# A change to a kernel

A Trainium2 kernel in raw Bass. Each change is traced through the code before it is run; then its result is given, and at the end why.

## The inputs

From the reference program:

~~~python
kernel_name = 'mk_seq_postln_d1_jaxref_r8_5803a8'
~~~

The reference program's inputs, by name, type and shape:

~~~text
L0_attn_x: float32 [16, 512, 128]
L0_attn_wg_w: float32 [128, 128]
L0_attn_wg_b: float32 [128]
L0_attn_wq_w: float32 [128, 128]
L0_attn_wq_b: float32 [128]
L0_attn_wk_w: float32 [128, 128]
L0_attn_wk_b: float32 [128]
L0_attn_wv_w: float32 [128, 128]
L0_attn_wv_b: float32 [128]
L0_attn_out_w: float32 [128, 128]
L0_attn_out_b: float32 [128]
L0_ffn_gate_w: float32 [16, 128]
L0_ffn_Wg: float32 [16, 512, 128]
L0_ffn_Wu: float32 [16, 512, 128]
L0_ffn_Wd: float32 [16, 128, 512]
L0_ffn_Sg: float32 [256, 128]
L0_ffn_Su: float32 [256, 128]
L0_ffn_Sd: float32 [128, 256]
~~~

## The kernel

This version passes the check below. Parts that the changes do not touch are left out, as marked.

~~~python
from contextlib import ExitStack
import numpy as np
import concourse.bass as bass
from concourse import mybir
F32 = mybir.dt.float32
F32R = mybir.dt.float32r
F16 = mybir.dt.float16
U16 = mybir.dt.uint16
I32 = mybir.dt.int32
ACT = mybir.ActivationFunctionType
ALU = mybir.AluOpType
AX = mybir.AxisListType
P = 128
D = 128
HEADS = 16
HD = D // HEADS
NB = 16
SEQ = 512
TPB = SEQ // P
T = NB * SEQ
NT = T // P
E = 16
CAP = 2 * T // E
ST = CAP // P
HALF = CAP // 2
HT = ST // 2
I = 512
IC = I // P
SC = 2
ROW = D + E
NC = NT // 8
LN_EPS = 1e-5
WEIGHTS_AT = (0, 4, 6)
LAG = 2
FT = 8
NG = NT // FT
FG = 4
# ... lines 38 to 52 left out
def program(nc, x, xT, wq, wkvg, wo, bcols, brow, bv, bo, consts, iota, gateT, wsgu, wsd, wgu, wd, out):
    with ExitStack() as ctx:
        def sb(name, shape, dt=F32):
            return ctx.enter_context(nc.sbuf_tensor(name, shape, dt))
# ... lines 57 to 60 left out
                def carve(shape, dt=F32):
                    n = int(np.prod(shape[1:]))
                    assert at[0] + n <= size
                    part = whole[:, at[0]:at[0] + n]
                    at[0] += n
                    if dt != F32:
                        part = part.bitcast(dt)
                    dims = "abcd"[:len(shape) - 1]
                    sizes = dict(zip(dims, shape[1:]))
                    return part.rearrange(f"p ({' '.join(dims)}) -> p {' '.join(dims)}", **sizes)
                return carve
            return layout
        def sem(name):
            return ctx.enter_context(nc.semaphore(name))
        def wait(eng, s, v):
            if not (isinstance(v, int) and v <= 0):
                eng.wait_ge(s, v)
        def wait_apart(eng, s, v):
            wait(eng, s, v)
            if not isinstance(v, int):
                eng.sem_inc(s_apart, 1)
        def landed(i, par, ndma=1):
            return 16 * ndma * (i // 2 + 1) if isinstance(i, int) else (i - par) * (8 * ndma) + 16 * ndma
        def live(b, n=NB):
            return not isinstance(b, int) or 0 <= b < n
        def sweep(eng, step, lag, peel=4, first=0, stop=NB):
            for i in range(first, peel):
                step(i, i % 2)
            with eng.Fori(peel // 2, stop // 2) as j:
                step(j * 2, 0)
                step(j * 2 + 1, 1)
            for i in range(stop, stop + lag):
                step(i, i % 2)
        rows = nc.dram_tensor("rows", [T, ROW], F32, kind="Internal").ap()
        acc = nc.dram_tensor("acc", [T, D], F32, kind="Internal").ap()
# ... lines 96 to 102 left out
        same_expert = cst[:, C_SAME:C_SAME + P]
# ... lines 104 to 136 left out
        mv = at([P, 2, TPB, 2])
        veps, rstd = at([P, 2, TPB]), at([P, 2, TPB])
        LG = sb("LG", [P, NT, E])
        S = sb("S", [P, 8, NT // 8, E])
        SE = sb("SE", [P, CAP])
        stat = sb("stat", [P, 3, NT])
        top = sb("top", [P, CAP], U16)
        rest = sb("rest", [P, CAP], U16)
        junk = sb("junk", [P, CAP], F16)
        cnt, cand, step, quota, thrf = (sb(n, [P, 1]) for n in ("cnt", "cand", "step", "quota", "thrf"))
        bit = sb("bit", [P, 2])
        thr_top, thr_rest, thr = (sb(n, [P, 1], I32) for n in ("thr_top", "thr_rest", "thr"))
        tiecnt = sb("tiecnt", [P, 2])
        need, tieoff = sb("need", [P, 1]), sb("tieoff", [P, 1])
        gtm, eqm, tiesel, sel = (sb(n, [P, CAP], F16) for n in ("gtm", "eqm", "tiesel", "sel"))
        rank = sb("rank", [P, CAP])
        M = sb("M", [P, E, NT])
        G = sb("G", [P, E, NT])
        gprev, nsel, base = (sb(n, [P, E]) for n in ("gprev", "nsel", "base"))
        off = sb("off", [P, E + 1])
        C16 = sb("C16", [P, E, NT], F16)
        tab = sb("tab", [P, E, NT + 1], F16)
        U = sb("U", [P, CAP], F16)
# ... lines 160 to 177 left out
        with nc.sbuf_tensor("X1", [P, NT, D], F32) as X1, nc.sbuf_tensor("X1T", [P, T], F32) as X1T:
# ... lines 179 to 184 left out
        bank = [ctx.enter_context(nc.psum_tensor(f"bank{n}", [P, 512], F32)) for n in range(6)]
        wide = ctx.enter_context(nc.psum_tensor("wide", [P, 2, 512], F32))
        psK, psV, psG, psQ, psN, psOT = bank
        psYT, psKB = wide[:, 0, :], wide[:, 1, :]
        ND = D + HEADS
        kb_kv, kb_nd, kb_lg = psKB[:, 0:D + 1], psKB[:, ND:2 * ND], psKB[:, 2 * ND:2 * ND + TPB * E]
        psN3 = psN[:, 0:(TPB - 1) * ND].rearrange("p (t n) -> p t n", n=ND)
        psSG, psSU, psSO, psTOT = bank[0:2], bank[2:4], bank[4], bank[5]
        psX, psGG, psUU = bank[0:2], bank[2:4], bank[4:6]
        psXT = psGG
        s_apart, s_pool0, s_dve0, s_bhi, s_blo, s_qb = (sem(n) for n in ("s_apart", "s_pool0", "s_dve0", "s_bhi", "s_blo", "s_qb"))
# ... lines 196 to 203 left out
        s_ops, s_r, s_bns, s_mv, s_veps, s_rstd, s_ln = (
            sem(n) for n in ("s_ops", "s_r", "s_bns", "s_mv", "s_veps", "s_rstd", "s_ln"))
        s_x1tps, s_x1Ts, s_lgps, s_lg, s_X1, s_X1T = (
            sem(n) for n in ("s_x1tps", "s_x1Ts", "s_lgps", "s_lg", "s_X1", "s_X1T"))
        s_row = [sem(f"s_row{n}") for n in range(2)]
        s_soft, s_exp, s_score_rows = sem("s_soft"), sem("s_exp"), sem("s_score_rows")
        s_sgps, s_sups, s_sops = sem("s_sgps"), sem("s_sups"), sem("s_sops")
        s_sgg, s_suc, s_hs, s_so, s_acc = (sem(n) for n in ("s_sgg", "s_suc", "s_hs", "s_so", "s_acc"))
        s_accst = [sem(f"s_accst{n}") for n in range(2)]
        s_sT, s_SE, s_cnt, s_tot, s_step, s_thr, s_cand, s_bit, s_top, s_quota = (
            sem(n) for n in ("s_sT", "s_SE", "s_cnt", "s_tot", "s_step", "s_thr", "s_cand", "s_bit", "s_top", "s_quota"))
        s_pick, s_pickps = sem("s_pick"), sem("s_pickps")
        s_U, s_cps, s_cmp, s_cntt, s_idx = (sem(n) for n in ("s_U", "s_cps", "s_cmp", "s_cntt", "s_idx"))
        s_wt = [sem(f"s_wt{n}") for n in range(2)]
        s_gath = [[sem(f"s_gath{n}{h}") for h in range(2)] for n in range(2)]
        s_scat = [sem(f"s_scat{n}") for n in range(2)]
        s_trps, s_xhi, s_xlo, s_whi, s_wlo, s_idxs, s_score, s_eoT, s_backps = (
            sem(n) for n in ("s_trps", "s_xhi", "s_xlo", "s_whi", "s_wlo", "s_idxs", "s_score", "s_eoT", "s_backps"))
        s_ggps, s_uups, s_gg, s_h, s_hhi, s_hlo, s_eops, s_eo = (
            sem(n) for n in ("s_ggps", "s_uups", "s_gg", "s_h", "s_hhi", "s_hlo", "s_eops", "s_eo"))
        s_fin = [sem(f"s_fin{n}") for n in range(FG)]
        s_fbns, s_fmv, s_fveps, s_frstd, s_fshift, s_flast, s_fln, s_out = (
            sem(n) for n in ("s_fbns", "s_fmv", "s_fveps", "s_frstd", "s_fshift", "s_flast", "s_fln", "s_out"))
        NPROJ, NATTN, NLATER = 3, 5, 3
        NPOOL0, NDVE0 = 5, 4
        NTOP, NREST = 14, 16
        SOFT = 5
        SPLIT = NC - 1
        NCOUNT = NTOP + 1 + NREST
        block = ctx.enter_context(nc.Block())
        @block.sync
        def _(sp):
            def attention(i, par):
                if live(i):
                    wait(sp, s_gps, i - 1)
                    sp.dma_start(xTb[:, par, :], xT[bass.ds(i, 1)].rearrange("o p n -> p (o n)")).then_inc(s_xT[par], 16)
                    wait(sp, s_xb, i - 1)
                    sp.dma_start(xt[:, par], x_tok[:, bass.ds(i * TPB, TPB), :]).then_inc(s_xt[par], 16)
                if isinstance(i, int) and i == 0:
                    for dst, src in ((cst[:, :], consts), (bv_s[:, :], bv), (bo_s[:, :, :], bo.unsqueeze(1).broadcast_to([P, TPB, D])),
                                     (wo_s[:, :], wo), (gateT_s[:, :], gateT)):
                        sp.dma_start(dst, src).then_inc(s_wattn, 16)
                    for dst, src in ((SE[:, :], iota), (wsgu_s[:, :, :], wsgu), (wsd_s[:, :, :], wsd)):
                        sp.dma_start(dst, src).then_inc(s_wlater, 16)
                if live(i - 2):
                    wait(sp, s_ln, i - 1)
                    sp.dma_start(rows_tok[:, bass.ds((i - 2) * TPB, TPB), 0:D], x1[:, par]).then_inc(s_row[par], 16)
            sp.dma_start(wkvg_s[:, :], wkvg).then_inc(s_wproj, 16)
            sweep(sp, attention, LAG)
            def weights(e, par):
                wait(sp, s_wlo, (e - 1) * 3)
                sp.dma_start(wgu_s[:, par], wgu[bass.ds(e, 1)].rearrange("o p g i -> p (o g) i")).then_inc(s_wt[par], 16)
                sp.dma_start(wd_s[:, par], wd[bass.ds(e, 1)].rearrange("o p c d -> p (o c) d")).then_inc(s_wt[par], 16)
# ... lines 257 to 263 left out
            for g in range(8):
                sp.dma_start(rows_tok.rearrange("p (c g) r -> p g c r", g=8)[:, g, :, D:ROW], S[:, g]).then_inc(s_score_rows, 16)
            def shared(i, par):
                b, q = i - 1, 1 - par
                if live(b):
                    wait(sp, s_acc, b + 1)
                    sp.dma_start(acc_tok[:, bass.ds(b * TPB, TPB), :], so[:, q]).then_inc(s_accst[q], 16)
# ... lines 271 to 274 left out
            def load(g, k):
                wait(sp, s_fbns, g - FG + 1)
                sp.dma_start(X1[:, bass.ds(g * FT, FT), :], acc_tok[:, bass.ds(g * FT, FT), :]).then_inc(s_fin[k], 16)
# ... lines 278 to 285 left out
                sp.dma_start(out_tok[:, bass.ds(g * FT, FT), :], X1[:, bass.ds(g * FT, FT), :]).then_inc(s_out, 16)
            sp.wait_ge(s_out, 16 * NG)
        @block.gpsimd
        def _(pool):
            pool.memset(v1[:, 0, :, D:D + 1], 1.0).then_inc(s_pool0, 1)
            pool.memset(v1[:, 1, :, D:D + 1], 1.0).then_inc(s_pool0, 1)
            pool.memset(neghalf[:, :], -0.5).then_inc(s_pool0, 1)
            pool.memset(gprev[:, :], 0.0).then_inc(s_pool0, 1)
            pool.memset(off[:, E:E + 1], 0.0).then_inc(s_pool0, 1)
            pool.wait_ge(s_pool0, NPOOL0)
            pool.wait_ge(s_wattn, 16 * NATTN)
            def attention(i, par):
                b, q = i - 1, 1 - par
                if live(i):
                    pool.wait_ge(s_xt[par], landed(i, par))
                    wait(pool, s_r, i - 1)
                    pool.tensor_tensor(xb[:, par], xt[:, par], bo_s[:, :, :], ALU.add).then_inc(s_xb, 1)
                if live(i - 2):
                    wait(pool, s_ln, i - 1)
                    pool.tensor_copy(X1[:, bass.ds((i - 2) * TPB, TPB), :], x1[:, par]).then_inc(s_X1, 1)
                if live(b):
                    wait_apart(pool, s_mv, b + 1)
                    pool.tensor_scalar(veps[:, q], mv[:, q, :, 1], LN_EPS, None, ALU.add).then_inc(s_veps, 1)
                    wait(pool, s_veps, b + 1)
                    pool.tensor_tensor(rstd[:, q], veps[:, q], neghalf[:, 0:TPB], ALU.pow).then_inc(s_rstd, 1)
            sweep(pool, attention, LAG)
            def shared(i, par):
                b, q = i - 1, 1 - par
                if live(i):
                    for c in range(SC):
                        wait(pool, s_suc, i * SC + c + 1)
                        wait(pool, s_sops, i - 1)
                        pool.tensor_tensor(hs[:, par, c], sgg[:, c], suc[:, c], ALU.mult).then_inc(s_hs, 1)
                if live(b):
                    wait(pool, s_so, b + 1)
                    pool.tensor_tensor(so[:, q], so[:, q], X1[:, bass.ds(b * TPB, TPB), :], ALU.add).then_inc(s_acc, 1)
            sweep(pool, shared, 1, stop=NB - 2)
            for par in range(2):
# ... lines 324 to 349 left out
            def final(g, p):
                wait(pool, s_flast, g - 1)
                wait(pool, s_fln, g - 1)
                wait_apart(pool, s_fmv, g + 1)
                pool.tensor_scalar(fveps[:, p], fmv[:, p, :, 1], LN_EPS, None, ALU.add).then_inc(s_fveps, 1)
                wait(pool, s_fveps, g + 1)
                pool.tensor_tensor(frstd[:, p], fveps[:, p], neghalf[:, :], ALU.pow).then_inc(s_frstd, 1)
# ... lines 357 to 374 left out
            def attention(i, par):
                b, q = i - 1, 1 - par
                if live(i):
                    wait(act, s_kps, i + 1)
                    wait(act, s_kf, i - 1)
                    act.activation(nk[:, par], psK[:, :].rearrange("p (t d) -> p t d", d=D), ACT.Relu, scale=-1.0).then_inc(s_nk, 1)
                    wait(act, s_nk, i + 1)
                    act.activation(nk[:, par], nk[:, par], ACT.Exp, scale=-1.0).then_inc(s_ek, 1)
                    wait(act, s_vps, i + 1)
                    wait(act, s_kbps, i - 1)
                    act.activation(v1[:, par, :, 0:D], psV[:, :].rearrange("p (t d) -> p t d", d=D), ACT.Copy).then_inc(s_v, 1)
                if live(i):
                    wait(act, s_qps, i + 1)
                    wait(act, s_qf, i - 1)
                    act.activation(nq[:, par], psQ[:, :], ACT.Relu, bias=nqbias[:, :], scale=-1.0).then_inc(s_nq, 1)
                    wait(act, s_nq, i + 1)
                    act.activation(nq[:, par], nq[:, par], ACT.Exp, scale=-1.0).then_inc(s_eq, 1)
                if live(i):
                    wait(act, s_gps, i + 1)
                    wait(act, s_y, i - 1)
                    act.activation(gate[:, par], psG[:, :].rearrange("p (t d) -> p t d", d=D), ACT.Tanh, scale=0.5).then_inc(s_gate, 1)
                if live(b):
                    wait(act, s_ytps, b + 1)
                    wait(act, s_ops, b - 1)
                    act.activation(yT[:, q], psYT, ACT.Copy).then_inc(s_yT, 1)
                if live(i - 2):
                    wait(act, s_x1tps, i - 1)
                    wait(act, s_lgps, i - 3)
                    wait(act, s_X1T, i - 3)
                    act.activation(x1Ts[:, par], psOT[:, :], ACT.Copy).then_inc(s_x1Ts, 1)
                if isinstance(i, int) and i == NB:
                    act.wait_ge(s_soft, 2)
                    act.activation(LG[:, 0:8 * SPLIT, :], LG[:, 0:8 * SPLIT, :], ACT.Exp).then_inc(s_exp, 1)
                    act.wait_ge(s_wlater, 16 * NLATER)
                    act.activation(iota16[:, :], SE[:, :], ACT.Copy).then_inc(s_iota, 1)
                if live(i - 2):
                    wait(act, s_lgps, i - 1)
                    act.activation(LG[:, bass.ds((i - 2) * TPB, TPB), :], kb_lg.rearrange("p (t e) -> p t e", e=E),
                                   ACT.Copy).then_inc(s_lg, 1)
                    act.activation(X1T[:, bass.ds((i - 2) * SEQ, SEQ)], x1Ts[:, par], ACT.Copy).then_inc(s_X1T, 1)
# ... lines 415 to 417 left out
            def shared(i, par):
                b, q = i - 1, 1 - par
                if live(i):
                    for c in range(SC):
                        wait(act, s_sgps, i * SC + c + 1)
                        wait(act, s_hs, (i - 1) * SC + c + 1)
                        act.activation(sgg[:, c], psSG[c][:, :], ACT.Gelu).then_inc(s_sgg, 1)
                        wait(act, s_sups, i * SC + c + 1)
                        act.activation(suc[:, c], psSU[c][:, :], ACT.Copy).then_inc(s_suc, 1)
                if isinstance(i, int) and i == 0:
                    act.wait_ge(s_sT, 1)
                    act.wait_ge(s_iota, 1)
                    act.activation(SE[:, :].rearrange("p (h n) -> p h n", h=2), wide[:, :, :], ACT.Copy).then_inc(s_SE, 1)
                if live(b):
                    wait(act, s_sops, b + 1)
                    if not (isinstance(b, int) and b < 2):
                        act.wait_ge(s_accst[q], landed(b - 2, q))
                    act.activation(so[:, q], psSO[:, :].rearrange("p (t d) -> p t d", d=D), ACT.Copy).then_inc(s_so, 1)
# ... lines 436 to 438 left out
                def high(k):
                    wait(act, s_h, b * 2 * IC + k + 1)
                    wait(act, s_eops, b * 2 - 1 + k // IC)
                    act.activation(hTh[:, k % IC, k // IC * HALF:(k // IC + 1) * HALF], hraw[:, k % 2], ACT.Copy).then_inc(s_hhi, 1)
# ... lines 443 to 470 left out
            def final(g, p, tiles=FT - 1):
                wait(act, s_fshift, g + 1)
                for a in range(tiles):
                    v = X1[:, bass.ds(g * FT + a, 1), :].rearrange("p o d -> p (o d)")
                    last = act.activation(v, v, ACT.Identity, bias=fshift[:, p, a:a + 1], scale=frstd[:, p, a:a + 1])
                last.then_inc(s_fln, 1)
# ... lines 477 to 482 left out
        def _(dve):
# ... lines 484 to 496 left out
            def less_maximum(c0, c1, n):
                some = slice(8 * c0, 8 * c1)
                dve.wait_ge(s_lg, 8 * c1 // TPB)
                dve.tensor_reduce(stat[:, 0, some], LG[:, some, :], AX.X, ALU.max).then_inc(s_soft, 1)
                dve.wait_ge(s_soft, n + 1)
                dve.tensor_tensor(LG[:, some, :], LG[:, some, :], stat[:, 0, some].unsqueeze(2).broadcast_to([P, 8 * (c1 - c0), E]),
                                  ALU.subtract).then_inc(s_soft, 1)
            def inverse_sum(c0, c1, n):
                some = slice(8 * c0, 8 * c1)
                dve.wait_ge(s_exp, n // SOFT + 1)
                dve.tensor_reduce(stat[:, 1, some], LG[:, some, :], AX.X, ALU.add).then_inc(s_soft, 1)
                dve.wait_ge(s_soft, n + 3)
                dve.reciprocal(stat[:, 2, some], stat[:, 1, some]).then_inc(s_soft, 1)
            def scores(c0, c1, n):
                dve.wait_ge(s_soft, n + 4)
                for g in range(8):
                    tiles = slice(8 * c0 + g, 8 * c1, 8)
                    last = dve.tensor_tensor(S[:, g, c0:c1], LG[:, tiles, :], stat[:, 2, tiles].unsqueeze(2).broadcast_to([P, c1 - c0, E]), ALU.mult)
                last.then_inc(s_soft, 1)
            def attention(i, par):
# ... lines 517 to 519 left out
                if live(b):
# ... lines 521 to 533 left out
                    wait(dve, s_ytps, b - 1)
                    dve.scalar_tensor_tensor(y[:, q], gate[:, q], 1.0, y1[:, q], ALU.add, ALU.mult).then_inc(s_y, 1)
                if live(i - 2):
                    wait(dve, s_rstd, i - 1)
# ... lines 538 to 545 left out
                if live(i):
                    wait(dve, s_ek, i + 1)
                    wait(dve, s_kbps, i - 1)
                    dve.scalar_tensor_tensor(kf[:, par], psK[:, :].rearrange("p (t d) -> p t d", d=D), 1.0, nk[:, par],
                                             ALU.add, ALU.max).then_inc(s_kf, 1)
                    wait(dve, s_eq, i + 1)
                    wait(dve, s_ndps, i - 1)
                    dve.scalar_tensor_tensor(qf[:, par], psQ[:, :], q1bias[:, :], nq[:, par], ALU.add, ALU.max).then_inc(s_qf, 1)
                    if isinstance(i, int) and i == 0:
                        dve.wait_ge(s_wattn, 16 * NATTN)
                        dve.tensor_tensor(bv_s[:, :], bv_s[:, :], headmask, ALU.mult).then_inc(s_bv, 1)
                    wait(dve, s_kbps, i + 1)
                    wait(dve, s_ndps, i - 1)
                    wait(dve, s_kvks, i)
                    dve.tensor_tensor(kvh[:, :], kb_kv[:, 0:D], headmask, ALU.mult).then_inc(s_kvh, 1)
                    dve.tensor_scalar(kvks[:, par, D:ND], headsel2, kb_kv[:, D:D + 1], None, ALU.mult)
                    dve.wait_ge(s_bv, 1)
                    wait(dve, s_kvh, i + 1)
                    dve.scalar_tensor_tensor(kvks[:, par, 0:D], bv_s[:, :], kb_kv[:, D:D + 1], kvh[:, :], ALU.mult, ALU.add).then_inc(s_kvks, 1)
                if live(b):
                    wait(dve, s_ops, b + 1)
# ... lines 567 to 570 left out
                    wait(dve, s_x1tps, b - 1)
                    dve.tensor_tensor(x1[:, q], psOT[:, :].rearrange("p (t d) -> p t d", t=TPB), xb[:, q], ALU.add).then_inc(s_r, 1)
                    wait(dve, s_r, b + 1)
                    wait(dve, s_mv, b)
# ... lines 575 to 580 left out
                        last = dve.bn_aggr(mv[:, q, a, :], bns[:, a, :])
                    last.then_inc(s_mv, 1)
            sweep(dve, attention, LAG)
            less_maximum(SPLIT, NC, SOFT)
            dve.tensor_copy(ident16[:, :], ident).then_inc(s_cast, 1)
            dve.tensor_copy(diff16[:, :], cst[:, C_DIFF:C_DIFF + P]).then_inc(s_cast, 1)
            inverse_sum(SPLIT, NC, SOFT)
            scores(SPLIT, NC, SOFT)
            halves = SE[:, :].bitcast(U16).rearrange("p (n h) -> p n h", h=2)
            dve.memset(cand[:, :], float(2 ** (NTOP - 1))).then_inc(s_bit, 1)
            dve.memset(bit[:, 0:1], float(2 ** (NTOP - 1))).then_inc(s_bit, 1)
            dve.memset(quota[:, :], float(CAP)).then_inc(s_quota, 1)
            dve.wait_ge(s_SE, 1)
            dve.tensor_copy(top[:, :], halves[:, :, 1]).then_inc(s_top, 1)
            dve.wait_ge(s_bit, 2)
            dve.wait_ge(s_quota, 1)
            dve.wait_ge(s_top, 1)
            def search(bits, n, k, par):
                q = 1 - par
                wait(dve, s_cand, n - 1)
                dve.tensor_scalar(junk[:, :], bits[:, :], cand[:, :], None, ALU.is_ge, ALU.add, accum_out=cnt[:, :]).then_inc(s_cnt, 1)
                dve.tensor_scalar(bit[:, q:q + 1], bit[:, par:par + 1], 0.5, None, ALU.mult).then_inc(s_bit, 1)
                dve.wait_ge(s_tot, k)
                dve.tensor_scalar(step[:, :], psTOT[:, 0:1], quota[:, :], bit[:, par:par + 1], ALU.is_ge, ALU.mult).then_inc(s_step, 1)
                dve.wait_ge(s_bit, n + 2 * (1 + (bits is rest)))
                dve.wait_ge(s_step, n)
                dve.scalar_tensor_tensor(cand[:, :], step[:, :], bit[:, q:q + 1], cand[:, :], ALU.subtract, ALU.add).then_inc(s_cand, 1)
            for n in (1, 2):
                search(top, n, n, (n - 1) % 2)
            with dve.Fori(1, NTOP // 2) as j:
                search(top, j * 2 + 1, j * 2 + 1, 0)
                search(top, j * 2 + 2, j * 2 + 2, 1)
            dve.wait_ge(s_cand, NTOP)
            dve.tensor_scalar(thrf[:, :], cand[:, :], 0.5, None, ALU.subtract).then_inc(s_thr, 1)
            dve.wait_ge(s_thr, 1)
            dve.tensor_scalar(junk[:, :], top[:, :], thrf[:, :], None, ALU.is_gt, ALU.add, accum_out=cnt[:, :]).then_inc(s_cnt, 1)
            dve.scalar_tensor_tensor(rest[:, :], top[:, :], thrf[:, :], halves[:, :, 0], ALU.is_equal, ALU.mult).then_inc(s_top, 1)
            dve.tensor_scalar(thr_top[:, :], thrf[:, :], float(2 ** 16), None, ALU.mult).then_inc(s_thr, 1)
            dve.memset(cand[:, :], float(2 ** (NREST - 1))).then_inc(s_bit, 1)
            dve.memset(bit[:, 0:1], float(2 ** (NREST - 1))).then_inc(s_bit, 1)
            dve.wait_ge(s_tot, NTOP + 1)
            dve.tensor_scalar(quota[:, :], psTOT[:, 0:1], -1.0, float(CAP), ALU.mult, ALU.add).then_inc(s_quota, 1)
            dve.wait_ge(s_quota, 2)
            dve.wait_ge(s_top, 2)
            dve.wait_ge(s_bit, NTOP + 4)
            with dve.Fori(NTOP // 2, (NTOP + NREST) // 2) as j:
                search(rest, j * 2 + 1, j * 2 + 2, 0)
                search(rest, j * 2 + 2, j * 2 + 3, 1)
            dve.wait_ge(s_cand, NTOP + NREST)
            dve.tensor_scalar(thr_rest[:, :], cand[:, :], 0.5, None, ALU.subtract).then_inc(s_thr, 1)
            dve.wait_ge(s_thr, 3)
            dve.tensor_tensor(thr[:, :], thr_top[:, :], thr_rest[:, :], ALU.bitwise_or).then_inc(s_thr, 1)
            dve.wait_ge(s_thr, 4)
            vth = thr[:, :].bitcast(F32)
            dve.tensor_scalar(gtm[:, :], SE[:, :], vth, None, ALU.is_gt, ALU.add, accum_out=tiecnt[:, 0:1]).then_inc(s_pick, 1)
            dve.tensor_scalar(eqm[:, :], SE[:, :], vth, None, ALU.is_equal, ALU.add, accum_out=tiecnt[:, 1:2]).then_inc(s_pick, 1)
            dve.wait_ge(s_pickps, 1)
            dve.tensor_scalar(need[:, :], psTOT[:, 0:1], -1.0, float(CAP), ALU.mult, ALU.add).then_inc(s_pick, 1)
            dve.tensor_copy(tieoff[:, :], psTOT[:, 1:2]).then_inc(s_pick, 1)
            dve.wait_ge(s_pick, 4)
            dve.tensor_tensor_scan(rank[:, :], eqm[:, :], eqm[:, :], tieoff[:, :], ALU.add, ALU.max).then_inc(s_pick, 1)
            dve.wait_ge(s_pick, 5)
            dve.scalar_tensor_tensor(tiesel[:, :], rank[:, :], need[:, :], eqm[:, :], ALU.is_le, ALU.mult).then_inc(s_pick, 1)
            dve.wait_ge(s_pick, 6)
            dve.tensor_tensor(sel[:, :], tiesel[:, :], gtm[:, :], ALU.add).then_inc(s_pick, 1)
            dve.wait_ge(s_pickps, 2)
            selT = psTOT[:, :].bitcast(F16).rearrange("p (g c e) -> p g c e", g=8, c=8)
# ... lines 648 to 651 left out
            flat = [t[:, :, :].rearrange("p e t -> p (e t)") for t in (M, G)]
            dve.tensor_tensor_scan(flat[1], flat[0], flat[0], 0.0, ALU.add, ALU.max).then_inc(s_pick, 1)
            dve.wait_ge(s_pick, 9)
            dve.tensor_copy(gprev[:, 1:E], G[:, 0:E - 1, NT - 1]).then_inc(s_pick, 1)
            dve.wait_ge(s_pick, 10)
            dve.tensor_tensor(nsel[:, :], G[:, :, NT - 1], gprev[:, :], ALU.subtract).then_inc(s_pick, 1)
            dve.wait_ge(s_pickps, 3)
            dve.tensor_copy(off[:, 0:E], psTOT[:, 0:E]).then_inc(s_pick, 1)
            dve.wait_ge(s_pick, 12)
            dve.tensor_tensor(base[:, :], off[:, 0:E], gprev[:, :], ALU.subtract).then_inc(s_pick, 1)
            dve.wait_ge(s_pick, 13)
            dve.tensor_tensor(C16[:, :, :], G[:, :, :], base[:, :].unsqueeze(2).broadcast_to([P, E, NT]), ALU.add).then_inc(s_pick, 1)
            dve.tensor_copy(tab[:, :, NT], cst[:, C_BLK:C_BLK + E]).then_inc(s_pick, 1)
            def first_slots(e):
                wait_apart(dve, s_cps, e)
                dve.tensor_scalar(U[:, :], iota16[:, :], off[:, bass.ds(e, 1)], None, ALU.is_ge).then_inc(s_U, 1)
            dve.wait_ge(s_iota, 1)
            first_slots(0)
# ... lines 670 to 673 left out
            def routed(i, par):
                b, c, q = i - 3, i - 2, 1 - par
                def weights_low(n):
                    wait(dve, s_whi, c * 3 + n + 1)
                    if n < 2:
                        dve.tensor_tensor(wgul[:, par, n, :], wgu_s[:, par, n, :], wguh[:, par, n, :].bitcast(F32),
                                          ALU.subtract).then_inc(s_wlo, 1)
                    else:
                        dve.tensor_tensor(wdl[:, par], wd_s[:, par], wdh[:, par].bitcast(F32), ALU.subtract).then_inc(s_wlo, 1)
                def low(k):
                    part = slice(k // IC * HALF, (k // IC + 1) * HALF)
                    wait(dve, s_hhi, b * 2 * IC + k + 1)
                    dve.tensor_tensor(hTl[:, k % IC, part], hraw[:, k % 2], hTh[:, k % IC, part].bitcast(F32),
                                      ALU.subtract).then_inc(s_hlo, 1)
                if live(i):
                    first_slots(i + 1)
# ... lines 690 to 747 left out
            def shared_product(i, par):
                dve.wait_ge(s_hs, i * SC)
                for c in range(SC):
                    dve.wait_ge(s_suc, i * SC + c + 1)
                    dve.wait_ge(s_sops, i - 1)
                    dve.tensor_tensor(hs[:, par, c], sgg[:, c], suc[:, c], ALU.mult).then_inc(s_hs, 1)
            def shared_sum(b, q):
                dve.wait_ge(s_so, b + 1)
                dve.wait_ge(s_acc, b)
                dve.tensor_tensor(so[:, q], so[:, q], X1[:, b * TPB:(b + 1) * TPB, :], ALU.add).then_inc(s_acc, 1)
# ... lines 758 to 763 left out
            def final(g, k):
                p = k % 2
                dve.wait_ge(s_fin[k], 16 * (g // FG + 1) if isinstance(g, int) else (g - k) * 4 + 16)
                wait(dve, s_fmv, g)
                for a in range(FT):
                    last = dve.bn_stats(fbns[:, a, :], X1[:, bass.ds(g * FT + a, 1), :].rearrange("p o d -> p (o d)"))
                last.then_inc(s_fbns, 1)
                wait(dve, s_flast, g - 1)
                wait_apart(dve, s_fbns, g + 1)
                for a in range(FT):
                    last = dve.bn_aggr(fmv[:, p, a, :], fbns[:, a, :])
                last.then_inc(s_fmv, 1)
            def shift(g, k, tiles=FT - 1):
                p = k % 2
                wait(dve, s_frstd, g + 1)
                wait(dve, s_fln, g - 1)
                dve.scalar_tensor_tensor(fshift[:, p], fmv[:, p, :, 0], -1.0, frstd[:, p], ALU.mult, ALU.mult).then_inc(s_fshift, 1)
                for a in range(tiles, FT):
                    v = X1[:, bass.ds(g * FT + a, 1), :].rearrange("p o d -> p (o d)")
                    last = dve.tensor_scalar(v, v, fmv[:, p, a, 0:1], frstd[:, p, a:a + 1], ALU.subtract, ALU.mult)
                last.then_inc(s_flast, 1)
# ... lines 785 to 794 left out
        def _(pe):
# ... lines 796 to 798 left out
            def project(ps, i, par, n, bias=None):
                if bias is not None:
                    if isinstance(i, int) and i == 0:
                        pe.wait_ge(s_blo, bias + 1)
                    pe.matmul(ps[:, :], onespair[:, :], bpair[:, bias, :], start=True, stop=False)
                for a in range(TPB):
                    last = pe.matmul(ps[:, a * D:(a + 1) * D], xTb[:, par, a * P:(a + 1) * P], wkvg_s[:, n * D:(n + 1) * D],
                                     start=(bias is None), stop=(bias is None or a == TPB - 1))
                return last
            def attention(i, par):
                b, q = i - 1, 1 - par
                if live(i):
                    pe.wait_ge(s_xT[par], landed(i, par))
                    wait(pe, s_kf, i)
                    project(psK, i, par, 0, 0).then_inc(s_kps, 1)
                    wait(pe, s_v, i)
                    project(psV, i, par, 1).then_inc(s_vps, 1)
                    wait(pe, s_qf, i)
                    pe.matmul(psQ[:, :], wq_s[:, :], xTb[:, par], start=True, stop=True).then_inc(s_qps, 1)
                    wait(pe, s_gate, i)
                    project(psG, i, par, 2, 1).then_inc(s_gps, 1)
                if isinstance(i, int) and i == 1:
                    pe.wait_ge(s_wattn, 16 * NATTN)
                if live(b):
                    wait(pe, s_y, b + 1)
                    wait(pe, s_yT, b)
                    for a in range(TPB):
                        last = pe.transpose(psYT[:, a * P:(a + 1) * P], y[:, q, a, :], ident)
                    last.then_inc(s_ytps, 1)
                if live(i - 2):
                    wait(pe, s_ln, i - 1)
                    wait(pe, s_r, i - 1)
                    for a in range(TPB):
                        last = pe.transpose(psOT[:, a * P:(a + 1) * P], x1[:, par, a, :], ident)
                    last.then_inc(s_x1tps, 1)
                if live(i):
                    wait(pe, s_kf, i + 1)
                    wait(pe, s_v, i + 1)
                    wait(pe, s_y1, i)
                    wait(pe, s_lg, i - 2)
                    for a in range(TPB):
                        last = pe.matmul(kb_kv, kf[:, par, a, :], v1[:, par, a, :], start=(a == 0), stop=(a == TPB - 1))
                    last.then_inc(s_kbps, 1)
                if live(b):
                    wait(pe, s_yT, b + 1)
                    wait(pe, s_x1Ts, b)
                    for a in range(TPB):
                        last = pe.matmul(psOT[:, a * D:(a + 1) * D], yT[:, q, a * P:(a + 1) * P], wo_s[:, :], start=True, stop=True)
                    last.then_inc(s_ops, 1)
                if live(i - 2):
                    wait(pe, s_x1Ts, i - 1)
                    wait(pe, s_kvks, min(i + 1, NB) if isinstance(i, int) else i + 1)
                    for a in range(TPB):
                        last = pe.matmul(kb_lg[:, a * E:(a + 1) * E], x1Ts[:, par, a * P:(a + 1) * P], gateT_s[:, :], start=True, stop=True)
                    last.then_inc(s_lgps, 1)
                if live(i):
                    wait(pe, s_kvks, i + 1)
                    wait(pe, s_qf, i + 1)
                    for a in range(TPB):
                        nd = psN3[:, a, :] if a < TPB - 1 else kb_nd
                        if a == TPB - 1:
                            wait(pe, s_lg, i - 1)
                        last = pe.matmul(nd, qf[:, par, a * P:(a + 1) * P], kvks[:, par], start=True, stop=True)
                    last.then_inc(s_ndps, 1)
            def count(n):
                wait(pe, s_cnt, n)
                pe.matmul(psTOT[:, 0:1], same_expert, cnt[:, :], start=True, stop=True).then_inc(s_tot, 1)
            COUNTS = 3
            def shared(i, par, counts=COUNTS, middle=None):
                b, q = i - 1, 1 - par
                def between(n):
                    if n <= counts:
                        count((i - 1) * COUNTS + n)
                if live(i):
                    for c in range(SC):
                        wait(pe, s_sgg, i * SC + c - 1)
                        pe.matmul(psSG[c][:, :], wsgu_s[:, 0, c * P:(c + 1) * P], X1T[:, bass.ds(i * SEQ, SEQ)],
                                  start=True, stop=True).then_inc(s_sgps, 1)
                        wait(pe, s_suc, i * SC + c - 1)
                        pe.matmul(psSU[c][:, :], wsgu_s[:, 1, c * P:(c + 1) * P], X1T[:, bass.ds(i * SEQ, SEQ)],
                                  start=True, stop=True).then_inc(s_sups, 1)
                        between(c + 1)
                if middle:
                    middle()
                if live(b):
                    wait(pe, s_hs, b * SC + SC)
                    wait(pe, s_so, b)
                    for a in range(TPB):
                        for c in range(SC):
                            last = pe.matmul(psSO[:, a * D:(a + 1) * D], hs[:, q, c, a * P:(a + 1) * P], wsd_s[:, c, :],
                                             start=(c == 0), stop=(c == SC - 1))
                    last.then_inc(s_sops, 1)
                    between(3)
            def turn_scores():
                pe.wait_ge(s_soft, 2 * SOFT)
                for g in range(8):
                    last = pe.transpose(wide[:, g // 4, g % 4 * P:(g % 4 + 1) * P], S[:, g].rearrange("p c e -> p (c e)"), ident)
                last.then_inc(s_sT, 1)
            def tie_sums():
                pe.wait_ge(s_pick, 2)
                pe.matmul(psTOT[:, 0:1], same_expert, tiecnt[:, 0:1], start=True, stop=True)
                pe.matmul(psTOT[:, 1:2], earlier_run, tiecnt[:, 1:2], start=True, stop=True).then_inc(s_pickps, 1)
            def turn_selection():
                pe.wait_ge(s_pick, 7)
                pe.wait_ge(s_cast, 2)
                for g in range(8):
                    last = pe.transpose(psTOT[:, :].bitcast(F16)[:, g * P:(g + 1) * P], sel[:, g * P:(g + 1) * P], ident16[:, :])
                last.then_inc(s_pickps, 1)
            def earlier_partitions():
                pe.wait_ge(s_pick, 11)
                pe.matmul(psTOT[:, 0:E], upper, nsel[:, :], start=True, stop=True).then_inc(s_pickps, 1)
            def differences():
                pe.wait_ge(s_pick, 15)
                pe.wait_ge(s_SE, 1)
                for h in range(2):
                    last = pe.matmul(wide[:, h, :], diff16[:, :], C16[:, h * 8:h * 8 + 8, :].rearrange("p e t -> p (e t)"), start=True, stop=True)
                last.then_inc(s_pickps, 1)
            def slots(i):
                if isinstance(i, int) and i == 0:
                    pe.wait_ge(s_pick, 16)
                wait(pe, s_U, i + 1)
                wait(pe, s_idx, i)
                for a in range(ST):
                    last = pe.matmul(wide[:, a // HT, a % HT * (NT + 1):(a % HT + 1) * (NT + 1)], U[:, a * P:(a + 1) * P],
                                     tab[:, bass.ds(i, 1), :].rearrange("p o t -> p (o t)"), start=True, stop=True)
                last.then_inc(s_cps, 1)
            sweep(pe, attention, 0)
            for s in (s_kf, s_v, s_gate, s_qf):
                pe.wait_ge(s, NB)
            pe.wait_ge(s_wlater, 16 * NLATER)
            shared(0, 0, 0)
            attention(NB, 0)
            attention(NB + 1, 1)
            for s in (s_yT, s_y1, s_r, s_x1Ts, s_X1T, s_lg):
                pe.wait_ge(s, NB)
            turn_scores()
            shared(1, 1)
            with pe.Fori(1, 5) as j:
                shared(j * 2, 0)
                shared(j * 2 + 1, 1)
            shared(10, 0)
            shared(11, 1, NCOUNT - 10 * COUNTS)
            tie_sums()
            shared(12, 0, 0)
            turn_selection()
            shared(13, 1, 0, middle=earlier_partitions)
            differences()
            shared(14, 0, 0, middle=lambda: slots(0))
            shared(15, 1, 0, middle=lambda: slots(1))
            shared(16, 0, 0)
            for s, n in ((s_sgg, SC), (s_suc, SC), (s_so, 1)):
                pe.wait_ge(s, NB * n)
            pe.wait_ge(s_pick, 16)
            def product(ps, lhs, rhs, first, last):
                pe.matmul(ps, lhs[0], rhs[0], start=first, stop=False)
                pe.matmul(ps, lhs[0], rhs[1], start=False, stop=False)
                return pe.matmul(ps, lhs[1], rhs[0], start=False, stop=last)
            def turn_back(b, h):
                wait(pe, s_eoT, b * 2 + h + 1)
                for a in range(HT):
                    last = pe.transpose(psX[h][:, a * P:(a + 1) * P], eoT[:, h, a * P:(a + 1) * P], ident)
                last.then_inc(s_backps, 1)
            def routed(i, par):
# ... lines 962 to 964 left out
                if live(b):
                    wait(pe, s_wlo, b * 3 + 3)
                    for h in range(2):
# ... lines 968 to 970 left out
                        for m in range(IC):
# ... lines 972 to 977 left out
                            x2 = (xgTh[:, part], xgTl[:, part])
                            product(psGG[k % 2][:, :], (wguh[:, q, 0, chunk], wgul[:, q, 0, chunk]), x2, True, True).then_inc(s_ggps, 1)
                            product(psUU[k % 2][:, :], (wguh[:, q, 1, chunk], wgul[:, q, 1, chunk]), x2, True, True).then_inc(s_uups, 1)
                for h in range(2):
                    if live(b):
# ... lines 983 to 1001 left out
def kernel(**inputs):
# ... lines 1003 to 1005 left out
    arrays = {
# ... lines 1007 to 1012 left out
        "brow": np.tile(np.stack([g["L0_attn_wk_b"], g["L0_attn_wg_b"]]), (1, TPB)).reshape(1, -1),
# ... lines 1014 to 1025 left out
    args = [nc.dram_tensor(n, a.shape, mybir.dt.from_np(a.dtype), kind="ExternalInput").ap() for n, a in arrays.items()]
    args.append(nc.dram_tensor("out", (NB, SEQ, D), F32, kind="ExternalOutput").ap())
# ... lines 1028 to 1031 left out
~~~

## The check

Each version is built for the chip and then run in the instruction-level simulator with its race detector on. The run must end, and the outputs must be finite and agree with the reference within bounds. A version can fail by a data race, a semaphore race, a deadlock, NaN or inf, wrong values, a read of memory that it has not written, or a refusal by the build. The simulator fills memory that was never written with NaN and refuses most reads of bytes that still belong to an earlier tile.

## Change 1, to the kernel above

~~~diff
--- before.py
+++ after.py
@@ -143,8 +143,10 @@
         top = sb("top", [P, CAP], U16)
         rest = sb("rest", [P, CAP], U16)
         junk = sb("junk", [P, CAP], F16)
-        cnt, cand, step, quota, thrf = (sb(n, [P, 1]) for n in ("cnt", "cand", "step", "quota", "thrf"))
-        bit = sb("bit", [P, 2])
+        cnt, ge = sb("cnt", [P, 3]), sb("ge", [P, 3])
+        cand, cand_next, times = (sb(n, [P, 4]) for n in ("cand", "cand_next", "times"))
+        unit = sb("unit", [P, 2, 4])
+        step, quota, thrf = (sb(n, [P, 1]) for n in ("step", "quota", "thrf"))
         thr_top, thr_rest, thr = (sb(n, [P, 1], I32) for n in ("thr_top", "thr_rest", "thr"))
         tiecnt = sb("tiecnt", [P, 2])
         need, tieoff = sb("need", [P, 1]), sb("tieoff", [P, 1])
@@ -210,8 +212,8 @@
         s_sgps, s_sups, s_sops = sem("s_sgps"), sem("s_sups"), sem("s_sops")
         s_sgg, s_suc, s_hs, s_so, s_acc = (sem(n) for n in ("s_sgg", "s_suc", "s_hs", "s_so", "s_acc"))
         s_accst = [sem(f"s_accst{n}") for n in range(2)]
-        s_sT, s_SE, s_cnt, s_tot, s_step, s_thr, s_cand, s_bit, s_top, s_quota = (
-            sem(n) for n in ("s_sT", "s_SE", "s_cnt", "s_tot", "s_step", "s_thr", "s_cand", "s_bit", "s_top", "s_quota"))
+        s_sT, s_SE, s_cnt, s_tot, s_step, s_thr, s_cand, s_bit, s_top, s_quota, s_next = (
+            sem(n) for n in ("s_sT", "s_SE", "s_cnt", "s_tot", "s_step", "s_thr", "s_cand", "s_bit", "s_top", "s_quota", "s_next"))
         s_pick, s_pickps = sem("s_pick"), sem("s_pickps")
         s_U, s_cps, s_cmp, s_cntt, s_idx = (sem(n) for n in ("s_U", "s_cps", "s_cmp", "s_cntt", "s_idx"))
         s_wt = [sem(f"s_wt{n}") for n in range(2)]
@@ -225,8 +227,8 @@
         s_fbns, s_fmv, s_fveps, s_frstd, s_fshift, s_flast, s_fln, s_out = (
             sem(n) for n in ("s_fbns", "s_fmv", "s_fveps", "s_frstd", "s_fshift", "s_flast", "s_fln", "s_out"))
         NPROJ, NATTN, NLATER = 3, 5, 3
-        NPOOL0, NDVE0 = 5, 4
-        NTOP, NREST = 14, 16
+        NPOOL0, NDVE0 = 9, 4
+        NTOP, NREST = 7, 8
         SOFT = 5
         SPLIT = NC - 1
         NCOUNT = NTOP + 1 + NREST
@@ -292,6 +294,8 @@
             pool.memset(neghalf[:, :], -0.5).then_inc(s_pool0, 1)
             pool.memset(gprev[:, :], 0.0).then_inc(s_pool0, 1)
             pool.memset(off[:, E:E + 1], 0.0).then_inc(s_pool0, 1)
+            for n in range(4):
+                pool.memset(times[:, n:n + 1], float(n)).then_inc(s_pool0, 1)
             pool.wait_ge(s_pool0, NPOOL0)
             pool.wait_ge(s_wattn, 16 * NATTN)
             def attention(i, par):
@@ -587,47 +591,56 @@
             inverse_sum(SPLIT, NC, SOFT)
             scores(SPLIT, NC, SOFT)
             halves = SE[:, :].bitcast(U16).rearrange("p (n h) -> p n h", h=2)
-            dve.memset(cand[:, :], float(2 ** (NTOP - 1))).then_inc(s_bit, 1)
-            dve.memset(bit[:, 0:1], float(2 ** (NTOP - 1))).then_inc(s_bit, 1)
+            top_unit, rest_unit = float(4 ** (NTOP - 1)), float(4 ** (NREST - 1))
+            dve.memset(unit[:, 0, :], top_unit).then_inc(s_bit, 1)
             dve.memset(quota[:, :], float(CAP)).then_inc(s_quota, 1)
+            dve.wait_ge(s_pool0, NPOOL0)
+            dve.tensor_scalar(cand[:, :], times[:, :], top_unit, None, ALU.mult).then_inc(s_cand, 1)
             dve.wait_ge(s_SE, 1)
             dve.tensor_copy(top[:, :], halves[:, :, 1]).then_inc(s_top, 1)
-            dve.wait_ge(s_bit, 2)
+            dve.wait_ge(s_bit, 1)
             dve.wait_ge(s_quota, 1)
             dve.wait_ge(s_top, 1)
-            def search(bits, n, k, par):
-                q = 1 - par
-                wait(dve, s_cand, n - 1)
-                dve.tensor_scalar(junk[:, :], bits[:, :], cand[:, :], None, ALU.is_ge, ALU.add, accum_out=cnt[:, :]).then_inc(s_cnt, 1)
-                dve.tensor_scalar(bit[:, q:q + 1], bit[:, par:par + 1], 0.5, None, ALU.mult).then_inc(s_bit, 1)
-                dve.wait_ge(s_tot, k)
-                dve.tensor_scalar(step[:, :], psTOT[:, 0:1], quota[:, :], bit[:, par:par + 1], ALU.is_ge, ALU.mult).then_inc(s_step, 1)
-                dve.wait_ge(s_bit, n + 2 * (1 + (bits is rest)))
+            def round_of(bits, n, par):
+                q, again = 1 - par, int(bits is rest)
+                dve.wait_ge(s_cand, n + again)
+                for m in range(3):
+                    last = dve.tensor_scalar(junk[:, :], bits[:, :], cand[:, m + 1:m + 2], None, ALU.is_ge, ALU.add,
+                                             accum_out=cnt[:, m:m + 1])
+                last.then_inc(s_cnt, 1)
+                dve.tensor_scalar(unit[:, q, :], unit[:, par, :], 0.25, None, ALU.mult).then_inc(s_bit, 1)
+                dve.wait_ge(s_bit, n + 1 + again)
+                dve.scalar_tensor_tensor(cand_next[:, :], times[:, :], unit[:, q, 0:1], cand[:, 0:1].broadcast_to([P, 4]),
+                                         ALU.mult, ALU.add).then_inc(s_next, 1)
+                dve.wait_ge(s_tot, n + again)
+                dve.tensor_scalar(ge[:, :], psTOT[:, 0:3], quota[:, :], None, ALU.is_ge, ALU.add, accum_out=step[:, :]).then_inc(s_step, 1)
+                dve.wait_ge(s_next, n)
                 dve.wait_ge(s_step, n)
-                dve.scalar_tensor_tensor(cand[:, :], step[:, :], bit[:, q:q + 1], cand[:, :], ALU.subtract, ALU.add).then_inc(s_cand, 1)
-            for n in (1, 2):
-                search(top, n, n, (n - 1) % 2)
+                dve.scalar_tensor_tensor(cand[:, :], unit[:, par, :], step[:, :], cand_next[:, :], ALU.mult, ALU.add).then_inc(s_cand, 1)
+            round_of(top, 1, 0)
+            round_of(top, 2, 1)
             with dve.Fori(1, NTOP // 2) as j:
-                search(top, j * 2 + 1, j * 2 + 1, 0)
-                search(top, j * 2 + 2, j * 2 + 2, 1)
-            dve.wait_ge(s_cand, NTOP)
-            dve.tensor_scalar(thrf[:, :], cand[:, :], 0.5, None, ALU.subtract).then_inc(s_thr, 1)
+                round_of(top, j * 2 + 1, 0)
+                round_of(top, j * 2 + 2, 1)
+            round_of(top, NTOP, 0)
+            dve.wait_ge(s_cand, NTOP + 1)
+            dve.tensor_copy(thrf[:, :], cand[:, 0:1]).then_inc(s_thr, 1)
             dve.wait_ge(s_thr, 1)
-            dve.tensor_scalar(junk[:, :], top[:, :], thrf[:, :], None, ALU.is_gt, ALU.add, accum_out=cnt[:, :]).then_inc(s_cnt, 1)
+            dve.tensor_scalar(junk[:, :], top[:, :], thrf[:, :], None, ALU.is_gt, ALU.add, accum_out=cnt[:, 0:1]).then_inc(s_cnt, 1)
             dve.scalar_tensor_tensor(rest[:, :], top[:, :], thrf[:, :], halves[:, :, 0], ALU.is_equal, ALU.mult).then_inc(s_top, 1)
             dve.tensor_scalar(thr_top[:, :], thrf[:, :], float(2 ** 16), None, ALU.mult).then_inc(s_thr, 1)
-            dve.memset(cand[:, :], float(2 ** (NREST - 1))).then_inc(s_bit, 1)
-            dve.memset(bit[:, 0:1], float(2 ** (NREST - 1))).then_inc(s_bit, 1)
+            dve.memset(unit[:, 1, :], rest_unit).then_inc(s_bit, 1)
+            dve.tensor_scalar(cand[:, :], times[:, :], rest_unit, None, ALU.mult).then_inc(s_cand, 1)
             dve.wait_ge(s_tot, NTOP + 1)
             dve.tensor_scalar(quota[:, :], psTOT[:, 0:1], -1.0, float(CAP), ALU.mult, ALU.add).then_inc(s_quota, 1)
             dve.wait_ge(s_quota, 2)
             dve.wait_ge(s_top, 2)
-            dve.wait_ge(s_bit, NTOP + 4)
-            with dve.Fori(NTOP // 2, (NTOP + NREST) // 2) as j:
-                search(rest, j * 2 + 1, j * 2 + 2, 0)
-                search(rest, j * 2 + 2, j * 2 + 3, 1)
-            dve.wait_ge(s_cand, NTOP + NREST)
-            dve.tensor_scalar(thr_rest[:, :], cand[:, :], 0.5, None, ALU.subtract).then_inc(s_thr, 1)
+            dve.wait_ge(s_bit, NTOP + 2)
+            with dve.Fori((NTOP + 1) // 2, (NTOP + 1 + NREST) // 2) as j:
+                round_of(rest, j * 2, 1)
+                round_of(rest, j * 2 + 1, 0)
+            dve.wait_ge(s_cand, NTOP + NREST + 2)
+            dve.tensor_copy(thr_rest[:, :], cand[:, 0:1]).then_inc(s_thr, 1)
             dve.wait_ge(s_thr, 3)
             dve.tensor_tensor(thr[:, :], thr_top[:, :], thr_rest[:, :], ALU.bitwise_or).then_inc(s_thr, 1)
             dve.wait_ge(s_thr, 4)
@@ -862,13 +875,12 @@
                     last.then_inc(s_ndps, 1)
             def count(n):
                 wait(pe, s_cnt, n)
-                pe.matmul(psTOT[:, 0:1], same_expert, cnt[:, :], start=True, stop=True).then_inc(s_tot, 1)
-            COUNTS = 3
-            def shared(i, par, counts=COUNTS, middle=None):
+                pe.matmul(psTOT[:, 0:3], same_expert, cnt[:, :], start=True, stop=True).then_inc(s_tot, 1)
+            def shared(i, par, counts=None, middle=None):
                 b, q = i - 1, 1 - par
                 def between(n):
-                    if n <= counts:
-                        count((i - 1) * COUNTS + n)
+                    if counts and counts[n] is not None:
+                        count(counts[n])
                 if live(i):
                     for c in range(SC):
                         wait(pe, s_sgg, i * SC + c - 1)
@@ -877,7 +889,7 @@
                         wait(pe, s_suc, i * SC + c - 1)
                         pe.matmul(psSU[c][:, :], wsgu_s[:, 1, c * P:(c + 1) * P], X1T[:, bass.ds(i * SEQ, SEQ)],
                                   start=True, stop=True).then_inc(s_sups, 1)
-                        between(c + 1)
+                        between(c)
                 if middle:
                     middle()
                 if live(b):
@@ -888,7 +900,7 @@
                             last = pe.matmul(psSO[:, a * D:(a + 1) * D], hs[:, q, c, a * P:(a + 1) * P], wsd_s[:, c, :],
                                              start=(c == 0), stop=(c == SC - 1))
                     last.then_inc(s_sops, 1)
-                    between(3)
+                    between(2)
             def turn_scores():
                 pe.wait_ge(s_soft, 2 * SOFT)
                 for g in range(8):
@@ -926,26 +938,26 @@
             for s in (s_kf, s_v, s_gate, s_qf):
                 pe.wait_ge(s, NB)
             pe.wait_ge(s_wlater, 16 * NLATER)
-            shared(0, 0, 0)
+            shared(0, 0)
             attention(NB, 0)
             attention(NB + 1, 1)
             for s in (s_yT, s_y1, s_r, s_x1Ts, s_X1T, s_lg):
                 pe.wait_ge(s, NB)
             turn_scores()
-            shared(1, 1)
+            shared(1, 1, (1, None, 2))
             with pe.Fori(1, 5) as j:
-                shared(j * 2, 0)
-                shared(j * 2 + 1, 1)
-            shared(10, 0)
-            shared(11, 1, NCOUNT - 10 * COUNTS)
+                shared(j * 2, 0, (None, j * 3, None))
+                shared(j * 2 + 1, 1, (j * 3 + 1, None, j * 3 + 2))
+            shared(10, 0, (None, NCOUNT - 1, None))
+            shared(11, 1, (NCOUNT, None, None))
             tie_sums()
-            shared(12, 0, 0)
+            shared(12, 0)
             turn_selection()
-            shared(13, 1, 0, middle=earlier_partitions)
+            shared(13, 1, middle=earlier_partitions)
             differences()
-            shared(14, 0, 0, middle=lambda: slots(0))
-            shared(15, 1, 0, middle=lambda: slots(1))
-            shared(16, 0, 0)
+            shared(14, 0, middle=lambda: slots(0))
+            shared(15, 1, middle=lambda: slots(1))
+            shared(16, 0)
             for s, n in ((s_sgg, SC), (s_suc, SC), (s_so, 1)):
                 pe.wait_ge(s, NB * n)
             pe.wait_ge(s_pick, 16)
~~~

### Trace

1. The diff by hunk.
- Buffers: `cnt` becomes [P,3]. `ge`, `cand_next`, `times` and `unit` [P,2,4] are new, `cand` becomes [P,4], and `bit` goes.
- `s_next` is added. `NPOOL0` goes from 5 to 9, `NTOP, NREST` from 14, 16 to 7, 8, and so `NCOUNT` becomes 16.
- Pool: four memsets fill `times`.
- VectorE: `search` (one bit a round) becomes `round_of` (two bits), and the set-up, middle and end are rewritten.
- TensorE: `count` writes `psTOT[:, 0:3]`. `shared` takes a tuple of count numbers, and its calls are renumbered.

2. Space and names. The new SBUF tensors add about a hundred bytes per partition, and one semaphore is added. `times` columns 0..3 are written by Pool, with nine increments in all: five old and four new. VectorE runs `dve.wait_ge(s_pool0, NPOOL0)` with 9 before it reads `times`. Every `bit` user in the printed search is replaced.

3. Arithmetic, top half. `top_unit` = 4^6 = 4096, so `cand` = 0, 4096, 8192, 12288. Scores are at most 1.0, whose upper half is 0x3F80 = 16256, below 16384.
- The three counts go through `is_ge` against `quota`, and the accumulator gives `step` in 0..3.
- `cand_next` = times·unit/4 + cand[0], then `cand` = unit·step + `cand_next`. That is the new base plus 0, 1, 2, 3 quarter units.
- Round 7 has unit 1, so cand[0] is the largest integer whose count reaches the quota.
- Old code: before its last round the candidate was t+1. It ended at t+1.5 or t+0.5, less 0.5, which gives the same t+1 or t. Dropping the 0.5 is therefore right.

4. Arithmetic, low half. `rest_unit` = 4^7 = 16384 and eight rounds cover 16 bits. Quota is CAP minus the strictly greater count, as before. All values compared in the rounds are integers below 2^24. `thrf`·2^16 is a multiple of 65536 and exact in fp32.

5. Do the parities of `unit` line up? Round 1 reads slot 0 and writes slot 1. `Fori(1, 3)` runs n = 3, 4, 5, 6, and round 7 with par 0 writes slot 1. The memset then replaces `unit[:, 1, :]`. `Fori(4, 8)` starts `round_of(rest, 8, 1)`, which reads slot 1, and ends with n = 15, par 0. They do.

6. `s_bit`: the first memset gives 1, and round n gives n+1, awaited as n+1. After round 7 it is 8 and the memset gives 9, awaited as `NTOP + 2` = 9. Round 8 gives 10 and awaits 8+1+1 = 10. Round 15 gives 17 and awaits 17.

7. `s_cand`: the first write gives 1, round 1 awaits 1, and round 7 leaves 8, awaited as `NTOP + 1`. The restart write gives 9 and round 8 awaits 9. Round 15 leaves 17, awaited as `NTOP + NREST + 2` = 17. `s_next` and `s_step` reach n in round n. `s_thr` still reaches 1, 2, 3, 4.

8. Counts. `s_cnt` rises once a round (on the third count), once for the strictly-greater count (8), and then rounds 8..15 give 9..16. `s_tot` is awaited as n in the top half, 8 for the quota, and n+1 after that.
- TensorE: `shared(1)` does 1, 2. j=1 does 3, then 4, 5. j=2 does 6, 7, 8. j=4 does 12, 13, 14. `shared(10)` does 15 and `shared(11)` does 16. Each number occurs once, in order.
- Could a count block TensorE for good? Count n+1 needs only `s_tot` n and VectorE's own work. The printed Pool and ScalarE shared work needs nothing from the search. No cycle appears.

9. Is `cnt` overwritten while TensorE reads it? Round n passes `s_tot` before it writes `cand`, and round n+1 waits for that `s_cand`. The count at 8 reads columns 1 and 2 left by round 7, which are finite, and only column 0 is used. The next write to `cnt` follows `s_tot` 8.

10. `psTOT` is written by TensorE and read by VectorE in one bank. In the top half, count n+1 needs `s_cnt` n+1, raised after `s_cand`, hence after `s_step` n had completed; in the low half this holds for count n+2. The quota read is closed by `s_quota` 2 before round 8. `tie_sums` waits for `s_pick` 2, after the search has ended.

11. Same-engine reads of fresh data, which the Trainium skill's VectorE page says need a semaphore despite the DRAIN.
- `cand_next` reads `unit[:, q]` after the `s_bit` wait.
- The last operation reads `step` and `cand_next` after the `s_step` and `s_next` waits.
- The next round reads `cand` after `s_cand`. `thrf` is read after `s_thr` 1.
- The restart writes to `unit` and `cand` are awaited through `s_bit` 9 and `s_cand` 9.
- Overwriting `cand` after its readers: the counts are closed by `s_tot`, `cand_next` by `s_next`, and the `thrf` copy by `s_thr`.

12. `junk` is written three times in a round with no wait between. Is that a race? Nobody reads `junk`. The old code had one write a round, separated by `s_cand`. ScalarE, VectorE and Pool queues are strict FIFO, and the VectorE page says the next operation does not start until the pipe empties, naming the output hazard. The three writes therefore land in order. What stays unsettled is the detector: `wait(dve, s_fmv, g)` and `wait(act, s_X1T, i - 3)` suggest that it may want even write-after-read on one engine ordered. The three `cnt` columns are disjoint, and the increment on the last relies on in-order completion, as `last.then_inc(s_fbns, 1)` does.

13. Operand legality. `cand[:, m + 1:m + 2]`, `quota`, `step` and `unit[:, q, 0:1]` are [P,1] scalars. `ge` has one PSUM tensor input. The [P,4] broadcast of `cand[:, 0:1]` is a zero-step read. The matmul writes three fp32 columns in one bank.

14. Weighing. Values, semaphore totals, parities and count order all close. The riskiest new access is the repeated `junk` write within a round, closed on the chip by VectorE's in-order queue and drain, though a stricter detector could call it a data race. The forecast is a pass, with that as the main doubt.

Verdict before the run: it passes the check (chance of passing: 69 in 100).

### Result

The version failed with a data race.

~~~text
RaceCondition: Single-core race (core 0)
WRITE(junk) without proper synchronization with prior op WRITE(junk) which is DVE instruction #424, but this WRITE is only synchronized with DVE instructions through #423.
Prior Instruction I-2468 : DVE TensorScalarPtr wait:S[s_cand]>=1 out=[dt.float16@junk_set:[[1024, 128], [1, 1024]], dt.float32@cnt_set:[[3, 128], [1, 1]]] in=[dt.uint16@top_set:[[1024, 128], [1, 1024]], dt.float32@cand_set+1:[[4, 128], [1, 1]]] op0=AluOpType.is_ge reverse0=False op1=AluOpType.add reverse1=False apply_transpose=False is_tensor_scalar_addr=False is_scalar_tensor_tensor=False is_tensor_tensor_scan=False negate_second_output=False 
Current Instruction I-2469 : DVE TensorScalarPtr out=[dt.float16@junk_set:[[1024, 128], [1, 1024]], dt.float32@cnt_set+1:[[3, 128], [1, 1]]] in=[dt.uint16@top_set:[[1024, 128], [1, 1024]], dt.float32@cand_set+2:[[4, 128], [1, 1]]] op0=AluOpType.is_ge reverse0=False op1=AluOpType.add reverse1=False apply_transpose=False is_tensor_scalar_addr=False is_scalar_tensor_tensor=False is_tensor_tensor_scan=False negate_second_output=False 
~~~

## Trying a fix

Step 12 found this: in `round_of`, I-2468 (DVE #424) writes `junk` for m = 0, and I-2469 writes it again for m = 1, synchronized only through #423. The repair must separate the three writes; `gtm` and `eqm`, idle until the picks, supply two further targets.

~~~diff
--- before.py
+++ after.py
@@ -605,6 +605,6 @@
                 q, again = 1 - par, int(bits is rest)
                 dve.wait_ge(s_cand, n + again)
-                for m in range(3):
-                    last = dve.tensor_scalar(junk[:, :], bits[:, :], cand[:, m + 1:m + 2], None, ALU.is_ge, ALU.add,
+                for m, unused in enumerate((junk, gtm, eqm)):
+                    last = dve.tensor_scalar(unused[:, :], bits[:, :], cand[:, m + 1:m + 2], None, ALU.is_ge, ALU.add,
                                              accum_out=cnt[:, m:m + 1])
                 last.then_inc(s_cnt, 1)
~~~

The three writes of a round now touch distinct [P, CAP] F16 tensors, and the next round's writes follow the `s_cand` wait. The strictly-greater count follows `s_thr` 1; the real writes of `gtm` and `eqm` follow `s_thr` 4. No space or semaphore count changes. The remaining risk is a later fault that the early stop hid, perhaps in the disjoint `cnt` columns or renumbered counts; the recount finds none, so a pass is likely. Chance of passing: 88 in 100.

The patched version passed the check.

The run confirms that separate targets end the conflict and that no further fault shows; the patched version was not run on a chip. The patch cures the fault without a new wait and keeps the two-bit rounds whole. It gives up no overlap, but ties `gtm` and `eqm` to the search as scratch until the picks. The printed code shows no other place to mend.

## Why change 1 failed

The deciding rule comes from the message: two writes to the same bytes on VectorE need a wait or an explicit drain between them, even where nobody reads the bytes. Before the change, each round wrote `junk` once, and `wait(dve, s_cand, n - 1)` at the head of `search` separated that write from the previous round's.

On a chip harm is unlikely: `junk` is never read, so its final contents do not matter, and the three accumulator columns are disjoint. The VectorE page also describes a DRAIN for the output hazard, but warns that it does not make a read-after-write safe. Not run on a chip.

The trace in hindsight. Step 12 reached the exact writes and weighed them too lightly. It argued from the strict FIFO queue and the drain that they "therefore land in order", and left the detector "unsettled". That argument concerns the order on a chip; the check asks for an order that a wait or an explicit drain proves.

The printed code pointed to that stricter rule. In `final`, `wait(dve, s_fmv, g)` precedes rewriting `fbns`, ordering VectorE writes after VectorE's own earlier reads. Step 12's other example, `wait(act, s_X1T, i - 3)`, is also a same-engine ordering. The step noted that `s_cand` had separated the old code's `junk` writes and that the three new ones had no wait between them, and it took the queue and the drain for enough. Its account of the drain is also incomplete: the same page adds that a next operation which is not held starts earlier, so the statement that it waits until the pipe empties does not hold in general.

Its comparison with `last.then_inc(s_fbns, 1)` covers writes to disjoint slices `fbns[:, a, :]`, so it supports the `cnt` columns and not `junk`. Step 14 repeated the drain as the closing argument. The totals in steps 6, 7 and 8 hold: `s_bit` 17, `s_cand` 17, `s_cnt` 16. The passing run showed no second fault.

To carry over. When one instruction on an engine becomes several in a loop, check every output of each copy, the discarded elementwise output beside `accum_out` included. Under this race detector, overlapping writes on VectorE need a wait or an explicit drain between them, or separate destinations.
